# Filler matmuls on TensorE in the draining rounds of the tower pipeline and before the expert phase

A Trainium2 kernel in raw Bass, reviewed for correctness before it was run.

## The reference

~~~python
import numpy as np
import jax
import jax.numpy as jnp
def _softmax(x, axis=-1):
    return jax.nn.softmax(x, axis=axis)
def _gelu(x):
    return jax.nn.gelu(x, approximate=True)
def _silu(x):
    return jax.nn.silu(x)
def _sigmoid(x):
    return jax.nn.sigmoid(x)
def _layernorm(x, axis=-1, eps=1e-05):
    m = jnp.mean(x, axis=axis, keepdims=True)
    v = jnp.var(x, axis=axis, keepdims=True)
    return (x - m) / jnp.sqrt(v + eps)
def _scatter_add(tgt, idx, src, axis=0):
    return tgt.at[idx].add(src)
def _segment_sum(src, seg, n):
    return jax.ops.segment_sum(src, seg, n)
kernel_name = 'mk_audio_tower_d2_tok_audfeat768_r4_2b9d48'
def setup_inputs(seed: int=0):
    np.random.seed(seed)
    _w = jnp.asarray
    def _rec_inputs():
        import jax
        import jax.numpy as jnp
        _rk = jax.random.key(seed)
        x = -4.65018e-05 + 0.999886 * jax.random.normal(jax.random.fold_in(_rk, 1), (64, 256, 192), jnp.float32)
        return x
    x = _rec_inputs()
    def _L0_tok_setup():
        import jax, jax.numpy as jnp
        import numpy as np
        POOL_SIZE = 2
        STRIDE = 2
        CHANNELS = 192
        key = jax.random.key(seed)
        k1, = jax.random.split(key, 1)
        x = jax.random.normal(k1, (8, 2048, CHANNELS), dtype=jnp.float32)
        w = jnp.eye(CHANNELS, dtype=jnp.float32) * 2.0
        return {'x': x, 'w': w}
    _L0_tok_all = _L0_tok_setup()
    _L0_tok_in = {k: v for k, v in _L0_tok_all.items() if k in ('w',)}
    del _L0_tok_all
    def _L0_attn_setup():
        import jax, jax.numpy as jnp
        import numpy as np
        import math
        N_LAYER, N_EMBD, LAYER_ID = (12, 192, 0)
        B, T, C = (32, 256, N_EMBD)
        def _init_params():
            r01 = LAYER_ID / (N_LAYER - 1)
            r1a0 = 1.0 - LAYER_ID / N_LAYER
            h = np.arange(C, dtype=np.float32)
            time_decay = (-5.0 + 8.0 * (h / (C - 1)) ** (0.7 + 1.3 * r01)).astype(np.float32)
            zigzag = np.array([(i + 1) % 3 - 1 for i in range(C)], dtype=np.float32) * 0.5
            time_first = (np.ones(C, dtype=np.float32) * math.log(0.3) + zigzag).astype(np.float32)
            xlin = (np.arange(C, dtype=np.float32) / C).reshape(1, 1, C)
            time_mix_k = np.power(xlin, r1a0).astype(np.float32)
            time_mix_v = (np.power(xlin, r1a0) + 0.3 * r01).astype(np.float32)
            time_mix_r = np.power(xlin, 0.5 * r1a0).astype(np.float32)
            return (time_decay, time_first, time_mix_k, time_mix_v, time_mix_r)
        def _wkv(w, u, k, v):
            def step(carry, kv):
                p, q, o = carry
                kt, vt = kv
                no = jnp.maximum(o, u + kt)
                A = jnp.exp(o - no)
                Bc = jnp.exp(u + kt - no)
                y = (A * p + Bc * vt) / (A * q + Bc)
                no2 = jnp.maximum(w + o, kt)
                A2 = jnp.exp(w + o - no2)
                B2 = jnp.exp(kt - no2)
                return ((A2 * p + B2 * vt, A2 * q + B2, no2), y)
            b = k.shape[0]
            init = (jnp.zeros((b, C), jnp.float32), jnp.zeros((b, C), jnp.float32), jnp.full((b, C), -1e+38, jnp.float32))
            kT = jnp.swapaxes(k, 0, 1)
            vT = jnp.swapaxes(v, 0, 1)
            _, ys = jax.lax.scan(step, init, (kT, vT))
            return jnp.swapaxes(ys, 0, 1)
        key = jax.random.key(seed)
        ks = jax.random.split(key, 5)
        td, tf, tmk, tmv, tmr = _init_params()
        scale = 0.02
        return {'x': jax.random.normal(ks[0], (B, T, C), dtype=jnp.float32), 'time_decay': jnp.asarray(td), 'time_first': jnp.asarray(tf), 'time_mix_k': jnp.asarray(tmk), 'time_mix_v': jnp.asarray(tmv), 'time_mix_r': jnp.asarray(tmr), 'Wk': jax.random.normal(ks[1], (C, C), dtype=jnp.float32) * scale, 'Wv': jax.random.normal(ks[2], (C, C), dtype=jnp.float32) * scale, 'Wr': jax.random.normal(ks[3], (C, C), dtype=jnp.float32) * scale, 'Wo': jax.random.normal(ks[4], (C, C), dtype=jnp.float32) * scale}
    _L0_attn_all = _L0_attn_setup()
    _L0_attn_in = {k: v for k, v in _L0_attn_all.items() if k in ('time_decay', 'time_first', 'time_mix_k', 'time_mix_v', 'time_mix_r', 'Wk', 'Wv', 'Wr', 'Wo')}
    del _L0_attn_all
    def _L0_ffn_setup():
        import jax, jax.numpy as jnp
        import numpy as np
        B, S, D_IN, D_HID, D_OUT = (32, 128, 192, 768, 192)
        key = jax.random.key(seed)
        k1, k2, k3, k4 = jax.random.split(key, 4)
        init_k = float(np.sqrt(1.0 / D_IN))
        init_k2 = float(np.sqrt(1.0 / D_HID))
        x = jax.random.normal(k1, (B, S, D_IN), dtype=jnp.float32)
        in_weight = jax.random.uniform(k2, (D_HID, D_IN), dtype=jnp.float32, minval=-init_k, maxval=init_k)
        in_bias = jax.random.uniform(k3, (D_HID,), dtype=jnp.float32, minval=-init_k, maxval=init_k)
        out_weight = jax.random.uniform(k4, (D_HID, D_OUT), dtype=jnp.float32, minval=-init_k2, maxval=init_k2)
        return {'x': x, 'in_weight': in_weight, 'in_bias': in_bias, 'out_weight': out_weight}
    _L0_ffn_all = _L0_ffn_setup()
    _L0_ffn_in = {k: v for k, v in _L0_ffn_all.items() if k in ('in_weight', 'in_bias', 'out_weight')}
    del _L0_ffn_all
    def _L1_attn_setup():
        import jax, jax.numpy as jnp
        import numpy as np
        NHEAD = 12
        EPS = 1e-05
        def layernorm_nobias(x, gamma):
            mu = jnp.mean(x, axis=-1, keepdims=True)
            var = jnp.var(x, axis=-1, keepdims=True)
            return (x - mu) * jax.lax.rsqrt(var + EPS) * gamma
        key = jax.random.key(seed)
        ks = jax.random.split(key, 10)
        b, l, d = (4, 512, 192)
        s = d ** (-0.5)
        return {'x': jax.random.normal(ks[0], (b, l, d), jnp.float32), 'Wq': jax.random.normal(ks[1], (d, d), jnp.float32) * s, 'Wk': jax.random.normal(ks[2], (d, d), jnp.float32) * s, 'bk': jax.random.normal(ks[3], (d,), jnp.float32) * 0.02, 'Wv': jax.random.normal(ks[4], (d, d), jnp.float32) * s, 'bv': jax.random.normal(ks[5], (d,), jnp.float32) * 0.02, 'gq': jnp.ones((d,), jnp.float32), 'gk': jnp.ones((d,), jnp.float32), 'Wo': jax.random.normal(ks[6], (d, d), jnp.float32) * s, 'bo': jnp.zeros((d,), jnp.float32)}
    _L1_attn_all = _L1_attn_setup()
    _L1_attn_in = {k: v for k, v in _L1_attn_all.items() if k in ('Wq', 'Wk', 'bk', 'Wv', 'bv', 'gq', 'gk', 'Wo', 'bo')}
    del _L1_attn_all
    def _L1_ffn_setup():
        import jax, jax.numpy as jnp
        import numpy as np
        E, C, F, K = (8, 192, 768, 2)
        key = jax.random.key(seed)
        k0, k1, k2, k3 = jax.random.split(key, 4)
        B, T = (8, 512)
        return {'x': jax.random.normal(k0, (B, T, C), jnp.float32), 'router_w': jax.random.normal(k1, (E, C), jnp.float32) * 0.02, 'w1': jax.random.normal(k2, (E, C, F), jnp.float32) * 0.02, 'b1': jnp.zeros((E, F), jnp.float32), 'w2': jax.random.normal(k3, (E, F, C), jnp.float32) * 0.02, 'b2': jnp.zeros((E, C), jnp.float32)}
    _L1_ffn_all = _L1_ffn_setup()
    _L1_ffn_in = {k: v for k, v in _L1_ffn_all.items() if k in ('router_w', 'w1', 'b1', 'w2', 'b2')}
    del _L1_ffn_all
    return {'x': x, 'L0_tok_w': _L0_tok_in['w'], 'L0_attn_time_decay': _L0_attn_in['time_decay'], 'L0_attn_time_first': _L0_attn_in['time_first'], 'L0_attn_time_mix_k': _L0_attn_in['time_mix_k'], 'L0_attn_time_mix_v': _L0_attn_in['time_mix_v'], 'L0_attn_time_mix_r': _L0_attn_in['time_mix_r'], 'L0_attn_Wk': _L0_attn_in['Wk'], 'L0_attn_Wv': _L0_attn_in['Wv'], 'L0_attn_Wr': _L0_attn_in['Wr'], 'L0_attn_Wo': _L0_attn_in['Wo'], 'L0_ffn_in_weight': _L0_ffn_in['in_weight'], 'L0_ffn_in_bias': _L0_ffn_in['in_bias'], 'L0_ffn_out_weight': _L0_ffn_in['out_weight'], 'L1_attn_Wq': _L1_attn_in['Wq'], 'L1_attn_Wk': _L1_attn_in['Wk'], 'L1_attn_bk': _L1_attn_in['bk'], 'L1_attn_Wv': _L1_attn_in['Wv'], 'L1_attn_bv': _L1_attn_in['bv'], 'L1_attn_gq': _L1_attn_in['gq'], 'L1_attn_gk': _L1_attn_in['gk'], 'L1_attn_Wo': _L1_attn_in['Wo'], 'L1_attn_bo': _L1_attn_in['bo'], 'L1_ffn_router_w': _L1_ffn_in['router_w'], 'L1_ffn_w1': _L1_ffn_in['w1'], 'L1_ffn_b1': _L1_ffn_in['b1'], 'L1_ffn_w2': _L1_ffn_in['w2'], 'L1_ffn_b2': _L1_ffn_in['b2']}
def reference(x, L0_tok_w, L0_attn_time_decay, L0_attn_time_first, L0_attn_time_mix_k, L0_attn_time_mix_v, L0_attn_time_mix_r, L0_attn_Wk, L0_attn_Wv, L0_attn_Wr, L0_attn_Wo, L0_ffn_in_weight, L0_ffn_in_bias, L0_ffn_out_weight, L1_attn_Wq, L1_attn_Wk, L1_attn_bk, L1_attn_Wv, L1_attn_bv, L1_attn_gq, L1_attn_gk, L1_attn_Wo, L1_attn_bo, L1_ffn_router_w, L1_ffn_w1, L1_ffn_b1, L1_ffn_w2, L1_ffn_b2):
    import jax
    import jax.numpy as jnp
    def _L0_tok_ref(x, w):
        import jax, jax.numpy as jnp
        import numpy as np
        POOL_SIZE = 2
        STRIDE = 2
        CHANNELS = 192
        B, S, C = x.shape
        n_windows = (S - POOL_SIZE) // STRIDE + 1
        window = jnp.stack([x[:, i::STRIDE, :][:, :n_windows, :] for i in range(POOL_SIZE)], axis=2)
        scores = jnp.einsum('bnpc,cd->bnpd', window, w)
        weights = jax.nn.softmax(scores, axis=2)
        return jnp.sum(weights * window, axis=2)
    def _L0_attn_ref(x, time_decay, time_first, time_mix_k, time_mix_v, time_mix_r, Wk, Wv, Wr, Wo):
        import jax, jax.numpy as jnp
        import numpy as np
        import math
        N_LAYER, N_EMBD, LAYER_ID = (12, 192, 0)
        B, T, C = (32, 256, N_EMBD)
        def _init_params():
            r01 = LAYER_ID / (N_LAYER - 1)
            r1a0 = 1.0 - LAYER_ID / N_LAYER
            h = np.arange(C, dtype=np.float32)
            time_decay = (-5.0 + 8.0 * (h / (C - 1)) ** (0.7 + 1.3 * r01)).astype(np.float32)
            zigzag = np.array([(i + 1) % 3 - 1 for i in range(C)], dtype=np.float32) * 0.5
            time_first = (np.ones(C, dtype=np.float32) * math.log(0.3) + zigzag).astype(np.float32)
            xlin = (np.arange(C, dtype=np.float32) / C).reshape(1, 1, C)
            time_mix_k = np.power(xlin, r1a0).astype(np.float32)
            time_mix_v = (np.power(xlin, r1a0) + 0.3 * r01).astype(np.float32)
            time_mix_r = np.power(xlin, 0.5 * r1a0).astype(np.float32)
            return (time_decay, time_first, time_mix_k, time_mix_v, time_mix_r)
        def _wkv(w, u, k, v):
            def step(carry, kv):
                p, q, o = carry
                kt, vt = kv
                no = jnp.maximum(o, u + kt)
                A = jnp.exp(o - no)
                Bc = jnp.exp(u + kt - no)
                y = (A * p + Bc * vt) / (A * q + Bc)
                no2 = jnp.maximum(w + o, kt)
                A2 = jnp.exp(w + o - no2)
                B2 = jnp.exp(kt - no2)
                return ((A2 * p + B2 * vt, A2 * q + B2, no2), y)
            b = k.shape[0]
            init = (jnp.zeros((b, C), jnp.float32), jnp.zeros((b, C), jnp.float32), jnp.full((b, C), -1e+38, jnp.float32))
            kT = jnp.swapaxes(k, 0, 1)
            vT = jnp.swapaxes(v, 0, 1)
            _, ys = jax.lax.scan(step, init, (kT, vT))
            return jnp.swapaxes(ys, 0, 1)
        xx = jnp.pad(x, ((0, 0), (1, 0), (0, 0)))[:, :-1, :]
        xk = x * time_mix_k + xx * (1.0 - time_mix_k)
        xv = x * time_mix_v + xx * (1.0 - time_mix_v)
        xr = x * time_mix_r + xx * (1.0 - time_mix_r)
        k = jnp.einsum('btc,oc->bto', xk, Wk)
        v = jnp.einsum('btc,oc->bto', xv, Wv)
        r = jnp.einsum('btc,oc->bto', xr, Wr)
        sr = jax.nn.sigmoid(r)
        y = _wkv(time_decay, time_first, k, v)
        return jnp.einsum('btc,oc->bto', sr * y, Wo)
    def _L0_ffn_ref(x, in_weight, in_bias, out_weight):
        import jax, jax.numpy as jnp
        import numpy as np
        B, S, D_IN, D_HID, D_OUT = (32, 128, 192, 768, 192)
        lead = x.shape[:-1]
        xt = x.reshape(-1, in_weight.shape[1])
        h = jax.nn.gelu(jnp.einsum('td,hd->th', xt, in_weight) + in_bias, approximate=False)
        out = jnp.einsum('th,ho->to', h, out_weight)
        return out.reshape(*lead, out_weight.shape[1])
    def _L1_attn_ref(x, Wq, Wk, bk, Wv, bv, gq, gk, Wo, bo):
        import jax, jax.numpy as jnp
        import numpy as np
        NHEAD = 12
        EPS = 1e-05
        def layernorm_nobias(x, gamma):
            mu = jnp.mean(x, axis=-1, keepdims=True)
            var = jnp.var(x, axis=-1, keepdims=True)
            return (x - mu) * jax.lax.rsqrt(var + EPS) * gamma
        b, l, d = x.shape
        n = NHEAD
        hd = d // n
        scale = hd ** (-0.5)
        q = layernorm_nobias(x @ Wq.T, gq)
        k = layernorm_nobias(x @ Wk.T + bk, gk)
        v = x @ Wv.T + bv
        q = q.reshape(b, l, n, hd).transpose(0, 2, 1, 3)
        k = k.reshape(b, l, n, hd).transpose(0, 2, 1, 3)
        v = v.reshape(b, l, n, hd).transpose(0, 2, 1, 3)
        scores = jnp.einsum('bnqd,bnkd->bnqk', q, k) * scale
        attn = jax.nn.softmax(scores, axis=-2)
        o = jnp.einsum('bnqk,bnkd->bnqd', attn, v)
        o = o.transpose(0, 2, 1, 3).reshape(b, l, d)
        return o @ Wo.T + bo + x
    def _L1_ffn_ref(x, router_w, w1, b1, w2, b2):
        import jax, jax.numpy as jnp
        import numpy as np
        E, C, F, K = (8, 192, 768, 2)
        B, T, Cc = x.shape
        flat = x.reshape(-1, Cc)
        logits = flat @ router_w.T
        probs = jax.nn.softmax(logits.astype(jnp.float32), axis=-1)
        top_w, top_i = jax.lax.top_k(probs, K)
        top_w = (top_w / top_w.sum(-1, keepdims=True)).astype(x.dtype)
        out = jnp.zeros_like(flat)
        for e in range(E):
            w_e = jnp.sum(top_w * (top_i == e), axis=-1)[:, None]
            h = jax.nn.gelu(flat @ w1[e] + b1[e], approximate=False)
            out = out + w_e * (h @ w2[e] + b2[e])
        return out.reshape(B, T, Cc)
    h = _L0_tok_ref(x, L0_tok_w)
    h = h + _L0_attn_ref(_layernorm(h, axis=-1), L0_attn_time_decay, L0_attn_time_first, L0_attn_time_mix_k, L0_attn_time_mix_v, L0_attn_time_mix_r, L0_attn_Wk, L0_attn_Wv, L0_attn_Wr, L0_attn_Wo)
    h = h + _L0_ffn_ref(_layernorm(h, axis=-1), L0_ffn_in_weight, L0_ffn_in_bias, L0_ffn_out_weight)
    h = h + _L1_attn_ref(_layernorm(h, axis=-1), L1_attn_Wq, L1_attn_Wk, L1_attn_bk, L1_attn_Wv, L1_attn_bv, L1_attn_gq, L1_attn_gk, L1_attn_Wo, L1_attn_bo)
    h = h + _L1_ffn_ref(_layernorm(h, axis=-1), L1_ffn_router_w, L1_ffn_w1, L1_ffn_b1, L1_ffn_w2, L1_ffn_b2)
    return h
_drawn_inputs = setup_inputs
def setup_inputs(seed=0):
    import zlib
    import numpy as np
    out = dict(_drawn_inputs(seed))
    spreads = {'L1_attn_gq': (1.0, 0.6),
     'L1_attn_gk': (1.0, 0.6),
     'L1_attn_bo': (0.0, 0.1),
     'L1_ffn_b1': (0.0, 0.721),
     'L1_ffn_b2': (0.0, 0.1)}
    factors = {'L0_attn_time_first': 8.0,
     'L0_attn_time_mix_k': 8.0,
     'L0_attn_time_mix_v': 4.777,
     'L0_attn_time_mix_r': 8.0,
     'L0_attn_Wk': 8.0,
     'L0_attn_Wr': 8.0,
     'L0_ffn_in_bias': 2.733,
     'L1_attn_bk': 8.0,
     'L1_attn_bv': 4.352}
    for name, (base, spread) in spreads.items():
        noise = np.random.default_rng([zlib.crc32(name.encode()), seed]).standard_normal(out[name].shape)
        drawn = base * np.exp(spread * noise) if base else spread * noise
        out[name] = jnp.asarray(drawn.astype(out[name].dtype))
    for name, factor in factors.items():
        out[name] = (out[name] * factor).astype(out[name].dtype)
    return out
~~~

## The kernel before

This version passed the check below.

Parts that the change does not touch are left out, as marked.

~~~python
from contextlib import ExitStack
import concourse.bass as bass
from concourse import mybir
ALU = mybir.AluOpType
ACT = mybir.ActivationFunctionType
AX = mybir.AxisListType
F32 = mybir.dt.float32
F32R = mybir.dt.float32r
BF16 = mybir.dt.bfloat16
U32 = mybir.dt.uint32
I32 = mybir.dt.int32
P = 128
EPS = 1e-5
STATE_FLOOR = -1e38
Z_CAP = 60.0
class Chain:
    def __init__(self, engine, sem, per_round):
        self.engine, self.sem, self.per_round = engine, sem, per_round
    def begin(self, r, n=0):
        self.base, self.n = r * self.per_round, n
    def link(self, ins, alone=None):
        self.n += 1
# ... lines 23 to 28 left out
def build_tower(nc, a, out):
    NB, T2, C = a["x"].shape
    T = T2 // 2
    F = a["L0_ffn_upT"].shape[1]
    E = a["L1_ffn_routerT"].shape[1]
    HEADS, HD = 12, C // 12
    KC, CL = 2, C - P
    G = 4
    NG = NB // G
    N = G * T
    FM = F // P
    HJ, HC = 4, HEADS // 4
    ET = 512
    ES = ET // P
    REGION = NB * T + ET
    NT = NB * T * 2 // ET + E - 1
    MAXT = NB * T // ET
    HB, LB = 2, 4
    CH = 128
    INFO = 8
    ROW = INFO + C + CL
    assert T == P and N == 512 and 2 * CL == P and NT > 2 * LB
    rows_in = nc.dram_tensor("expert_rows_in", (E * REGION + ET, ROW), F32).ap()
    total = out.rearrange("b p c -> (b p) c")
    b1_columns = nc.dram_tensor("b1_columns", (E * P, FM), F32).ap()
    with ExitStack() as ctx:
        def sb(name, shape, dt=F32):
            return ctx.enter_context(nc.sbuf_tensor(name, shape, dt))
        ps = ctx.enter_context(nc.psum_tensor("ps", [P, 8, 512], F32))
# ... lines 58 to 64 left out
        def sg(name, shape, dt=F32):
            return towers.enter_context(nc.sbuf_tensor(name, shape, dt))
# ... lines 67 to 79 left out
        decay = sg("decay", [P, KC * G, T])
        w_up = sg("w_up", [P, KC, F])
        b_up = sg("b_up", [P, FM])
        w_down = sg("w_down", [P, FM, C])
# ... lines 84 to 227 left out
        S = {n: ctx.enter_context(nc.semaphore(n)) for n in names}
        e_w1 = [ctx.enter_context(nc.semaphore(f"e_w1_{b}")) for b in range(HB)]
        e_w2 = [ctx.enter_context(nc.semaphore(f"e_w2_{b}")) for b in range(HB)]
        e_bias = [ctx.enter_context(nc.semaphore(f"e_bias{b}")) for b in range(LB)]
        N_LOADS, SP_LOADS = 40, 14
        W1_LOADS, BIAS_LOADS = 3, 2
        e_rows_in = [ctx.enter_context(nc.semaphore(f"e_rows_in{b}")) for b in range(LB)]
# ... lines 235 to 239 left out
        def stages(i):
            if isinstance(i, int):
                return [i - n if 0 <= i - n < NG else None for n in range(-1, 5)]
            return [i - n for n in range(-1, 5)]
        def rounds(engine, round_):
            for i in range(-1, 5):
                round_(i)
            with engine.Fori(5, NG - 1) as i:
                round_(i)
            for i in range(NG - 1, NG + 4):
                round_(i)
        def expert_steps(engine, step, first):
# ... lines 252 to 259 left out
        def shift(t, d):
            i, u = t
            i, u = i + (u + d) // LB, (u + d) % LB
            if isinstance(i, int) and not 0 <= LB * i + u < NT:
                return None
            return (i, u)
# ... lines 266 to 269 left out
        def at_least(t, n):
            return not isinstance(t[0], int) or number(t) >= n
        def chunked(w, ap):
            return [(w[:, 0], ap[0:P]), (w[:, 1], ap[CL:C])]
# ... lines 274 to 276 left out
        def _(sp):
# ... lines 278 to 295 left out
            for dst, src in loads[-4:]:
                sp.dma_start(dst, src, allow_slow_non_contiguous=True).then_inc(S["weights_in"], 16)
            assert len(loads) == SP_LOADS, len(loads)
            def load_x(g):
# ... lines 300 to 305 left out
            def keep_h(g):
                sp.wait_ge(S["a_stats"], g + 1)
                if not isinstance(g, int) or g > 0:
                    sp.wait_ge(S["hB_ready"], g)
                sp.dma_start(hA_kept[:, :, :], hA[:, :, :]).then_inc(S["h_kept"], 16)
# ... lines 311 to 315 left out
            keep_h(2)
            with sp.Fori(3, NG - 1) as i:
                load_x(i + 1)
                keep_h(i)
                store_h(i - 3)
            keep_h(NG - 1)
            store_h(NG - 4)
            store_h(NG - 3)
            store_h(NG - 2)
            sp.wait_ge(S["pad_tile_ready"], 1)
            sp.dma_start(rows_in[E * REGION:E * REGION + ET, :].rearrange("(p s) c -> p s c", s=ES),
                         pad_tile).then_inc(S["pads_stored"], 16)
            sp.wait_ge(S["pads_ready"], 1)
            for e in range(E):
                at = sp.value_load(pad_row[0:1, e:e + 1], min_val=e * REGION, max_val=(e + 1) * REGION - 2 * ET)
                for half in range(2):
                    sp.dma_start(rows_in[bass.ds(at + half * ET, ET), :].rearrange("(p s) c -> p s c", s=ES),
                                 pad_tile).then_inc(S["pads_stored"], 16)
            store_h(NG - 1)
            sp.wait_ge(S["h_stored"], 16 * NG)
            sp.wait_ge(S["scattered"], 16 * 2 * G * NG)
            sp.wait_ge(S["table_ready"], 1)
            def load_rows(t):
# ... lines 339 to 376 left out
            sp.wait_ge(S["e_added"], 16 * ES * NT)
        @block.tensor
        def _(pe):
            def transposes(src, bank):
                for t in range(G):
                    for k in range(KC):
                        last = nc.tensor.transpose(ps[:, bank + k, t * T:(t + 1) * T],
                                                   src[:, t, k * CL:k * CL + P], ident[:, :])
                return last
            def rest(n):
                return slice(CL * (1 - n), CL * (1 - n) + CL)
            def channels_out(bank, w, rhs):
                for m in range(KC):
                    nc.tensor.matmul(ps[:, bank + m, :], w[:, m, m * CL:m * CL + P], rhs[:, m * N:(m + 1) * N],
                                     start=True, stop=False)
                for m in range(KC):
                    k = 1 - m
                    last = nc.tensor.matmul(ps[:, bank + m, :], w[rest(m), k, m * CL:m * CL + P],
                                            rhs[rest(m), k * N:(k + 1) * N], start=False, stop=True)
                return last
            def tokens_out(bank, xT, w):
# ... lines 398 to 403 left out
                for n, t in tiles:
                    nc.tensor.matmul(o(n, t), x(n, t, n), w[:, n, :], start=(t == 0), stop=False)
                for n, t in tiles:
                    last = nc.tensor.matmul(o(n, t), x(n, t, 1 - n)[rest(n)], w[rest(n), 1 - n, :],
                                            start=False, stop=(t == 1))
                return last
            def a_delta(g):
                pe.wait_ge(S["x_diffed"], g + 1)
                if not isinstance(g, int) or g > 0:
                    pe.wait_ge(S["v_ready"], g)
                transposes(xt, 0).then_inc(S["dT_psum"], 1)
# ... lines 415 to 417 left out
            def a_hidden(g):
                pe.wait_ge(S["a_hn"], g + 1)
                if not isinstance(g, int) or g > 0:
                    pe.wait_ge(S["hB_ready"], g)
                transposes(hnA, 0).then_inc(S["a_hT_psum"], 1)
# ... lines 423 to 438 left out
            def b_transposes(g):
                pe.wait_ge(S["b_hn"], g + 1)
                if not isinstance(g, int) or g > 1:
                    pe.wait_ge(S["hF_ready"], G * (g - 1))
                transposes(hnB, 2).then_inc(S["b_hT_psum"], 1)
            def c_transposes(g):
                pe.wait_ge(S["c_hn"], g + 1)
                if not isinstance(g, int) or g > 0:
                    pe.wait_ge(S["exp_ready"], 2 * G * g - 1)
                transposes(hnC, 4).then_inc(S["c_hT_psum"], 1)
            def r_transposes(g, gc):
                pe.wait_ge(S["r_hn"], g + 1)
                if gc is not None:
                    pe.wait_ge(S["qkv_out"], G * gc + G)
                transposes(hnR, 4).then_inc(S["r_hT_psum"], 1)
            def b_mlp_up(g, m):
                pe.wait_ge(S["b_hT"], g + 1)
                if m >= 2:
                    pe.wait_ge(S["hid_ready"], FM * g + m - 1)
                nc.tensor.matmul(ps[:, 2 + m % 2, :], w_up[:, m % 2, m * P:(m + 1) * P], hTB[:, m % 2, :],
                                 start=True, stop=False)
                if m % 2:
                    for n in range(2):
                        q = m - 1 + n
                        nc.tensor.matmul(ps[:, 2 + n, :], w_up[rest(n), 1 - n, q * P:(q + 1) * P],
                                         hTB[rest(n), 1 - n, :], start=False,
                                         stop=True).then_inc(S["up_psum"], 1)
            def b_mlp_down(g, ts):
                pe.wait_ge(S["hid_ready"], FM * g + FM)
                for t in ts:
                    for m in range(FM):
                        last = nc.tensor.matmul(ps[:, 2 + t // 2, (t % 2) * C:(t % 2 + 1) * C],
                                                hid[:, m, t * T:(t + 1) * T], w_down[:, m, :],
                                                start=(m == 0), stop=(m == FM - 1))
                if t == G - 1:
                    last.then_inc(S["down_psum"], 1)
            def c_qkv(g, ts):
                pe.wait_ge(S["c_hT"], g + 1)
                half = C + C // 2
                def o(t, n):
                    return ps[:, 4 + 2 * (t % 2) + n, 0:half]
                for t in ts:
                    if t == 1 and (not isinstance(g, int) or g > 0):
                        pe.wait_ge(S["exp_ready"], 2 * G * g)
                    if t >= 2:
                        pe.wait_ge(S["qkv_out"], G * g + t - 1)
                    for n in range(2):
                        nc.tensor.matmul(o(t, n), hTC[:, n, t * T:(t + 1) * T], w_qkv[:, n, n, :],
                                         start=True, stop=False)
                    nc.tensor.matmul(o(t, 0)[:, C:half], ones_bf[:, :], b_qkv[:, 0:C // 2], start=False, stop=False)
                    nc.tensor.matmul(o(t, 1), ones_bf[:, :], b_qkv[:, C // 2:2 * C], start=False, stop=False)
                for t in ts:
                    for n in range(2):
                        last = nc.tensor.matmul(o(t, n), hTC[rest(n), 1 - n, t * T:(t + 1) * T],
                                                w_qkv[rest(n), 1 - n, n, :], start=False, stop=True)
                    last.then_inc(S["qkv_psum"], 1)
            def heads_transposed(bank, src, t):
                for c in range(HC):
                    last = nc.tensor.transpose(ps[:, bank, c * P:(c + 1) * P],
                                               src[:, t, HJ * c:HJ * c + HJ, :].rearrange("p h d -> p (h d)"),
                                               ident[:, :])
                return last
            def counts(groups):
                pe.wait_ge(S["base_ready"], groups)
                nc.tensor.matmul(ps[:, 7, 0:E], ones_bf[:, :], run_bf[:, :],
                                 start=True, stop=True).then_inc(S["counts_psum"], 1)
            def c_keys(g, gr):
                if gr is not None:
                    pe.wait_ge(S["slots_ready"], gr + 1)
                pe.wait_ge(S["k_norm"], g + 1)
                if isinstance(gr, int) and gr == NG - 2:
                    counts(gr + 1)
                    pe.wait_ge(S["pads_ready"], 1)
                for t in range(G):
                    heads_transposed(4 + t, kpad, t).then_inc(S["kT_psum"], 1)
            def c_queries(g, t, gb=None):
                if t == 0:
                    pe.wait_ge(S["q_norm"], g + 1)
                    pe.wait_ge(S["kT_ready"], G * g + G)
                else:
                    pe.wait_ge(S["qT_ready"], G * g + t)
                    if gb is not None:
                        pe.wait_ge(S["hC_ready"], gb + 1)
                heads_transposed(7 if t == 0 else 3, qpad, t).then_inc(S["qT_psum"], 1)
            def c_scores(g, t, half):
                if half == 0:
                    pe.wait_ge(S["qT_ready"], G * g + t + 1)
                if t == 0:
                    pe.wait_ge(S["kT_ready"], G * g + G)
                else:
                    pe.wait_ge(S["exp_ready"], 2 * (G * g + t - 1) + half + 1)
                for c in range(HC):
                    for j in (2 * half, 2 * half + 1):
                        rows, heads = slice(32 * j, 32 * j + 32), slice(c * P, (c + 1) * P)
                        last = nc.tensor.matmul(ps[:, 4 + j, heads], kT[rows, t, heads], qT[rows, t % 2, heads],
                                                start=True, stop=True)
                last.then_inc(S["scores_psum"], 1)
            def c_values(g, t, gb):
                pe.wait_ge(S["vpad_ready"], G * g + t + 1)
                if t == 0 and gb is not None:
                    pe.wait_ge(S["hC_ready"], gb + 1)
                if t > 0:
                    pe.wait_ge(S["oT_ready"], G * g + t)
                for pairs in (range(0, 4), range(4, HEADS // 2)):
                    for odd in range(2):
                        for n in pairs:
                            rows = 32 * (n % 4)
                            last = nc.tensor.matmul(ps[rows:rows + 32, 2, n // 4 * P:(n // 4 + 1) * P],
                                                    vpad[:, t % 2, n, 32 * odd:32 * odd + 32],
                                                    probs[:, t % 2, 2 * n + odd, :],
                                                    start=(odd == 0), stop=(odd == 1))
                last.then_inc(S["oT_psum"], 1)
            def c_project(g, t):
                pe.wait_ge(S["oT_ready"], G * g + t + 1)
                if t == 0:
                    pe.wait_ge(S["qT_ready"], G * g + G)
                else:
                    pe.wait_ge(S["hF_ready"], G * g + t)
                for c, rows in enumerate((P, C - P + 1)):
                    last = nc.tensor.matmul(ps[:, 3, 0:C], oT[0:rows, t % 2, c, :], w_ao[0:rows, c, :],
                                            start=(c == 0), stop=(c == 1))
                last.then_inc(S["aproj_psum"], 1)
            def r_logits(g):
                pe.wait_ge(S["r_hT"], g + 1)
                for k, rows in enumerate((slice(0, P), rest(0))):
                    for t in range(G):
                        last = nc.tensor.matmul(ps[:, 6, t * E:(t + 1) * E], hTC[rows, k, t * T:(t + 1) * T],
                                                w_router[rows, k, :], start=(k == 0 and t == 0),
                                                stop=(k == KC - 1 and t == G - 1))
                last.then_inc(S["logits_psum"], 1)
            def r_places(g):
                pe.wait_ge(S["picked_ready"], g + 1)
                if not isinstance(g, int) or g > 0:
                    pe.wait_ge(S["base_ready"], g)
                def all_of(ap, n):
                    return ap.rearrange("p (o e) -> p o e", o=1).to_broadcast([P, n, E])
                place3 = ps[:, 7, 0:G * E].rearrange("p (t e) -> p t e", e=E)
                nc.tensor.matmul(place3, before[:, :], picked[:, :, :], start=True, stop=False)
                nc.tensor.matmul(place3, ones_bf[:, :], all_of(run_bf[:, :], G), start=False, stop=False)
                for t in range(G - 1):
                    last = nc.tensor.matmul(place3[:, t + 1:G, :], ones_bf[:, :], all_of(picked[:, t, :], G - 1 - t),
                                            start=False, stop=(t == G - 2))
                last.then_inc(S["place_psum"], 1)
            def round_(i):
                gn, ga, gb, gc, gr, gs = stages(i)
                if gs is not None: r_places(gs)
                if gc is not None: b_mlp_up(gc, 4)
                if gc is not None: b_mlp_up(gc, 5)
                if gr is not None: c_keys(gr, gs)
                if gc is not None: b_mlp_down(gc, (0,))
                if gr is not None: c_queries(gr, 0)
                if gc is not None: b_mlp_down(gc, (1,))
                if gr is not None: c_scores(gr, 0, 0)
                if gc is not None: b_mlp_down(gc, (2,))
                if gc is not None: b_mlp_down(gc, (3,))
                if gr is not None: c_scores(gr, 0, 1)
                if gb is not None: a_project(gb, ga)
                if gr is not None: c_queries(gr, 1, gc)
                if gr is not None: c_scores(gr, 1, 0)
                if ga is not None: a_hidden(ga)
                if gr is not None: c_scores(gr, 1, 1)
                if gr is not None: c_queries(gr, 2, gc)
                if gr is not None: c_values(gr, 0, gc)
                if gr is not None: c_scores(gr, 2, 0)
                if ga is not None: a_r(ga)
                if gr is not None: c_scores(gr, 2, 1)
                if gr is not None: c_queries(gr, 3, gc)
                if ga is not None: a_k(ga)
                if gr is not None: c_values(gr, 1, gc)
                if gr is not None: c_scores(gr, 3, 0)
                if gr is not None: c_project(gr, 0)
                if gr is not None: c_scores(gr, 3, 1)
                if gr is not None: c_project(gr, 1)
                if ga is not None: a_v(ga)
                if gr is not None: c_values(gr, 2, gc)
                if gc is not None: c_transposes(gc)
                if gn is not None: a_delta(gn)
                if gr is not None: c_project(gr, 2)
                if gr is not None: c_values(gr, 3, gc)
                if gr is not None: c_project(gr, 3)
                if gc is not None: c_qkv(gc, (0, 1))
                if gb is not None: b_transposes(gb)
                if gc is not None: c_qkv(gc, (2, 3))
                if gn is not None: a_scores(gn)
                if gb is not None: b_mlp_up(gb, 0)
                if gr is not None: r_transposes(gr, gc)
                if gb is not None: b_mlp_up(gb, 1)
                if gr is not None: r_logits(gr)
                if gb is not None: b_mlp_up(gb, 2)
                if gb is not None: b_mlp_up(gb, 3)
            pe.wait_ge(S["weights_in"], 16 * N_LOADS)
            pe.wait_ge(S["pool_consts"], 1)
            pe.wait_ge(S["dve_consts"], 1)
            pe.wait_ge(S["b1_in"], 16)
            nc.tensor.transpose(ps[0:P, 7, 0:E * FM], b1_rows,
                                ident[0:E * FM, 0:E * FM]).then_inc(S["b1_psum"], 1)
            pe.wait_ge(S["b1_ready"], 1)
            rounds(pe, round_)
            pe.wait_ge(S["slots_ready"], NG)
            counts(NG)
            def e_transposes(t):
                j, u = number(t), t[1]
                pe.wait_ge(e_rows_in[u], (t[0] + 1) * 16)
                if at_least(t, 1):
                    pe.wait_ge(S["x_low"], j)
                    pe.wait_ge(S["e_hid"], FM * (j - 1) + 4)
                for s in range(ES):
                    for k in range(2):
                        last = nc.tensor.transpose(ps[:, 2 + k, s * P:(s + 1) * P],
                                                   ex[u][:, s, INFO + k * CH:INFO + (k + 1) * CH], ident[:, :])
                last.then_inc(S["e_xT_psum"], 1)
            def e_up(t):
                j, b = number(t), t[1] % HB
                pe.wait_ge(S["x_low"], j + 1)
                pe.wait_ge(S["w_high"], j + 1)
                pe.wait_ge(S["w_low"], j + 1)
                if at_least(t, 1):
                    pe.wait_ge(S["e_hid"], FM * j)
                for m in range(FM):
                    if m >= 4:
                        pe.wait_ge(S["e_hid"], FM * j + m - 3)
                    f = slice(m * P, (m + 1) * P)
                    terms = [(w1_hi[b][:, 0, f], x_hl[b][:, 0, :]), (w1_hi[b][:, 1, f], x_hl[b][:, 1, :]),
                             (w1_hi[b][:, 0, f], x_lo[b][:, :]), (w1_lo[b][:, 0, f], x_hl[b][:, 0, :]),
                             (w1_lo[b][:, 1, f], x_hl[b][:, 1, :])]
                    for n, (w, x) in enumerate(terms):
                        last = nc.tensor.matmul(ps[:, m % 4, :], w, x, start=(n == 0), stop=(n == len(terms) - 1))
                    last.then_inc(S["e_up_psum"], 1)
            def e_down(t):
                j, b = number(t), t[1] % HB
                pe.wait_ge(S["e_hid"], FM * j + FM)
                pe.wait_ge(S["e_hid_low"], FM * j + FM)
                pe.wait_ge(S["w2_split"], j + 1)
                if at_least(t, 1):
                    pe.wait_ge(S["e_y"], j)
                for s in range(ES):
                    q = slice(s * P, (s + 1) * P)
                    for m in range(FM):
                        nc.tensor.matmul(ps[:, 4 + s, 0:2 * C], h_hi[b][:, m, q], w2_hl[b][:, m, :],
                                         start=(m == 0), stop=False)
                        last = nc.tensor.matmul(ps[:, 4 + s, 0:C], h_lo[b][:, m, q], w2_hl[b][:, m, 0:C],
                                                start=False, stop=(m == FM - 1))
                last.then_inc(S["e_down_psum"], 1)
            def e_step(t):
                if shift(t, 1):
                    e_up(shift(t, 1))
                if shift(t, 2):
                    e_transposes(shift(t, 2))
                if shift(t, 0):
                    e_down(t)
            expert_steps(pe, e_step, -2)
        @block.scalar
        def _(act):
            def two(bank, rows, cols):
                return ps[0:rows, bank:bank + 2, 0:cols]
            def normalise(dst, src, scale, bias, ts):
                for n, t in enumerate(ts):
                    last = nc.scalar.activation(dst(n), src(n), ACT.Identity, bias=bias[:, t:t + 1],
                                                scale=scale[:, t:t + 1])
                return last
            def ln_out(g, name, dst, src, scale, bias):
                act.wait_ge(S[f"{name}_rstd"], g + 1)
                normalise(lambda t: dst[:, t, :], lambda t: src[:, t, :], scale, bias,
                          range(G)).then_inc(S[f"{name}_hn"], 1)
            def r_out(g):
                if not isinstance(g, int) or g > 0:
                    act.wait_ge(S["scattered"], 16 * 2 * G * g)
                ln_out(g, "r", hnR, resC, rstdR, shiftR)
            def c_residual(g):
                act.wait_ge(S["c_rstd"], g + 1)
                if not isinstance(g, int) or g > 0:
                    act.wait_ge(S["r_hn"], g)
                    act.wait_ge(S["h_stored"], 16 * g)
                normalise(lambda t: resC[:, t, :], lambda t: hC[:, t, :], twiceC, shiftC,
                          range(G)).then_inc(S["res_ready"], 1)
            def heads(ap):
                return ap.rearrange("p (h d) -> p h d", d=HD)
            def c_k_norm(g):
                act.wait_ge(S["qk_rstd"], g + 1)
                normalise(lambda t: kpad[:, t, :, 0:HD], lambda t: heads(qk[:, t, 1, :]), rstd_qk, shift_qk,
                          range(1, 2 * G, 2)).then_inc(S["k_norm"], 1)
            def c_q_norm(g):
                act.wait_ge(S["qk_rstd"], g + 1)
                normalise(lambda t: qpad[:, t, :, 0:HD], lambda t: heads(qk[:, t, 0, :]), rstd_qk, shift_qk,
                          range(0, 2 * G, 2)).then_inc(S["q_norm"], 1)
            def a_delta(g):
                act.wait_ge(S["dT_psum"], g + 1)
                nc.scalar.activation(dT.rearrange("p (k n) -> p k n", k=KC), two(0, P, N),
                                     ACT.Copy).then_inc(S["dT_ready"], 1)
            def a_scores(g):
                act.wait_ge(S["tok_psum"], g + 1)
                nc.scalar.activation(tanh_d.rearrange("p (h t) c -> p h (t c)", h=2), two(0, P, 2 * C),
                                     ACT.Tanh, scale=0.5).then_inc(S["tanh_ready"], 1)
            def a_hidden(g):
                act.wait_ge(S["a_hT_psum"], g + 1)
                nc.scalar.activation(hTA[:, :, 1:T + 1],
                                     two(0, P, N).rearrange("p k (g t) -> p (k g) t", t=T),
                                     ACT.Copy).then_inc(S["a_hT"], 1)
            def a_gate(g):
                act.wait_ge(S["r_psum"], g + 1)
                nc.scalar.activation(tanh_r[:, :].rearrange("p (k n) -> p k n", k=KC), two(0, P, N),
                                     ACT.Tanh, scale=0.5).then_inc(S["tanh_r_ready"], 1)
            def a_kv(g, name, dst):
                act.wait_ge(S[f"{name}_psum"], g + 1)
                nc.scalar.activation(dst[:, :].rearrange("p (k n) -> p k n", k=KC), two(0, P, N),
                                     ACT.Copy).then_inc(S[f"{name}_ready"], 1)
            def a_keep_exp(g):
                act.wait_ge(S["keep_arg"], g + 1)
                nc.scalar.activation(keep[:, :, 1:T], keep[:, :, 1:T], ACT.Exp).then_inc(S["keep_ready"], 1)
            def a_take_exp(g):
                act.wait_ge(S["take_arg"], g + 1)
                nc.scalar.activation(take, take, ACT.Exp).then_inc(S["take_ready"], 1)
            def a_z_exp(g):
                act.wait_ge(S["z_ready"], g + 1)
                nc.scalar.activation(z_s, z_s, ACT.Exp).then_inc(S["zexp_ready"], 1)
            def transposed(g, name, dst, bank):
                act.wait_ge(S[f"{name}_hT_psum"], g + 1)
                nc.scalar.activation(dst[:, :, :], two(bank, P, N), ACT.Copy).then_inc(S[f"{name}_hT"], 1)
            def b_gelu(g, m):
                act.wait_ge(S["up_psum"], FM * g + m + 1)
                nc.scalar.activation(hid[:, m, :], ps[:, 2 + m % 2, :], ACT.Gelu,
                                     bias=b_up[:, m:m + 1]).then_inc(S["hid_ready"], 1)
            def c_qkv(g, t):
                act.wait_ge(S["qkv_psum"], G * g + t + 1)
                if not isinstance(g, int) or g > 0:
                    act.wait_ge(S["vpad_ready"], G * (g - 1) + t + 1)
                bank = 4 + 2 * (t % 2)
                nc.scalar.activation(qk[:, t, :, :], two(bank, P, C), ACT.Copy)
                nc.scalar.activation(v_s[:, t, :].rearrange("p (two c) -> p two c", two=2),
                                     ps[:, bank:bank + 2, C:C + C // 2], ACT.Copy).then_inc(S["qkv_out"], 1)
            def c_queries(g, t):
                act.wait_ge(S["qT_psum"], G * g + t + 1)
                nc.scalar.activation(qT[:, t % 2, :], queries_bank(t), ACT.Copy).then_inc(S["qT_ready"], 1)
            def c_exps(g, t, half):
                act.wait_ge(S["max_ready"], 2 * (G * g + t) + half + 1)
                for j in (2 * half, 2 * half + 1):
# ... lines 775 to 787 left out
            def r_gap(g):
                act.wait_ge(S["gap_ready"], g + 1)
                if not isinstance(g, int) or g > 0:
                    act.wait_ge(S["scattered"], 16 * 2 * G * g)
                nc.scalar.activation(rowR[:, :, 0], gap[:, :], ACT.Tanh, scale=-0.5).then_inc(S["egap_ready"], 1)
# ... lines 793 to 841 left out
            loads = [
                *chunked(w_up, a["L0_ffn_upT"]),
                (b_up[:, :], a["L0_ffn_bias"]),
                (w_down[:, :, :], a["L0_ffn_out_weight"].rearrange("(m p) n -> p m n", p=P)),
# ... lines 846 to 861 left out
            for dst, src in gaps:
                act.dma_start(dst, src, allow_slow_non_contiguous=True).then_inc(S["weights_in"], 16)
            n_gam = len(gaps)
            bv = row(a["L1_attn_bv"]).to_broadcast([P, C])
# ... lines 866 to 915 left out
        def _(pool):
# ... lines 917 to 961 left out
            def r_tokens(g):
                tokens.begin(g)
                if not isinstance(g, int) or g > 0:
                    pool.wait_ge(S["scattered"], 16 * 2 * G * g)
                    stand_alone(pool)
# ... lines 967 to 969 left out
            def r_scatter(g):
                pool.wait_ge(S["slots_ready"], g + 1)
                pool.wait_ge(S["r_twice"], g + 1)
                if isinstance(g, int) and g == NG - 1:
                    pool.wait_ge(S["pads_stored"], 16 * (2 * E + 1))
                stand_alone(pool)
# ... lines 976 to 981 left out
            def round_(i):
                _, ga, gb, gc, gr, gs = stages(i)
                if gs is not None: r_tokens(gs)
                if ga is not None: rstd(ga, "a", rstdA[:, :], shiftA[:, :], mvA, G)
                if gc is not None: rstd(gc, "c", rstdC[:, :], shiftC[:, :], mvC, G)
                if gs is not None: r_count(gs)
                if gs is not None: r_scatter(gs)
                if gb is not None: rstd(gb, "b", rstdB[:, :], shiftB[:, :], mvB, G)
                if gr is not None: rstd(gr, "r", rstdR[:, :], shiftR[:, :], mvR, G)
# ... lines 991 to 1018 left out
        def _(dve):
# ... lines 1020 to 1074 left out
            def a_tokens(g):
                dve.wait_ge(S["tanh_ready"], g + 1)
                if not isinstance(g, int) or g > 0:
                    dve.wait_ge(S["h_kept"], 16 * g)
                tok.begin(g)
# ... lines 1080 to 1095 left out
            M = KC * N
# ... lines 1097 to 1186 left out
            def c_max(g, t, half):
                dve.wait_ge(S["scores_psum"], 2 * (G * g + t) + half + 1)
                nc.vector.tensor_reduce(nmax[:, t, 2 * half:2 * half + 2, :],
                                        ps[:, 4 + 2 * half:6 + 2 * half, 0:HC * P]
                                        .rearrange("p j (c q) -> p j c q", q=P),
                                        AX.X, ALU.max, negate=True).then_inc(S["max_ready"], 1)
            def c_values(g, t):
                vch.begin(g, t)
# ... lines 1195 to 1222 left out
            def pad_fill():
                table.begin(0)
                link = table.link
                dve.wait_ge(S["a_stats"], NG)
                link(nc.vector.memset(pad_tile, 0.0))
                nc.vector.tensor_copy(pad_tile[:, :, 4], pad_token[:, :]).then_inc(S["pad_tile_ready"], 1)
# ... lines 1229 to 1233 left out
            def r_pick(g):
                if isinstance(g, int) and g == NG - 2:
                    pad_fill()
                link = route.link
# ... lines 1238 to 1246 left out
                nc.vector.tensor_tensor(gap[:, :], top8[:, :, 1], top8[:, :, 0],
                                        ALU.subtract).then_inc(S["gap_ready"], 1)
                if not isinstance(g, int) or g > 0:
                    dve.wait_ge(S["scattered"], 16 * 2 * G * g)
                link(nc.vector.tensor_copy(rowR[:, :, 2:4], top_i[:, :, 0:2]))
# ... lines 1252 to 1255 left out
                link(last)
                if not isinstance(g, int) or g > 0:
                    dve.wait_ge(S["base_ready"], g)
                nc.vector.tensor_tensor(picked[:, :, :], hot[:, 0, :, :], hot[:, 1, :, :],
                                        ALU.add).then_inc(S["picked_ready"], 1)
            def r_place(g):
# ... lines 1262 to 1275 left out
                route.end()
                if isinstance(g, int) and g == NG - 2:
                    pad_rows()
            def round_(i):
# ... lines 1280 to 1346 left out
            dve.sem_inc(S["table_ready"], 1)
            dve.wait_ge(S["scattered"], 16 * 2 * G * NG)
            dve.wait_ge(S["h_stored"], 16 * NG)
            table.end()
            exp_chain = Chain(dve, S["d_exp"], 4)
# ... lines 1352 to 1414 left out
def kernel(**inputs):
# ... lines 1416 to 1445 left out
    for name, v in laid.items():
        v = _np.ascontiguousarray(v)
        arrays[f"in_{name}"] = v
        args[name] = nc.dram_tensor(f"in_{name}", v.shape, _mybir.dt.from_np(v.dtype), kind="ExternalInput").ap()
    B, T2, C = w["x"].shape
    out = nc.dram_tensor("out_0", (B, T2 // 2, C), _mybir.dt.float32, kind="ExternalOutput").ap()
# ... lines 1452 to 1454 left out
~~~

## The change

The change keeps TensorE busy where the pipeline drains, so that its clock does not fall back to the cold rate before the expert matmuls. A helper `dense(n)` issues `n` full 128x128x512 matmuls from the resident `w_up` weights into PSUM bank 0 and discards the result. It is called at points in rounds `i >= NG` where TensorE would wait on other engines. Fourteen more matmuls cover the gap between the final `counts(NG)` and the first expert transposes.

~~~diff
--- before.py
+++ after.py
@@ -578,13 +578,19 @@
                 for t in range(G - 1):
                     last = nc.tensor.matmul(place3[:, t + 1:G, :], ones_bf[:, :], all_of(picked[:, t, :], G - 1 - t),
                                             start=False, stop=(t == G - 2))
                 last.then_inc(S["place_psum"], 1)
+            def dense(n):
+                for _ in range(n):
+                    nc.tensor.matmul(ps[:, 0, :], w_up[:, 0, 0:P], w_up[:, 1, 0:N], start=True, stop=True)
             def round_(i):
                 gn, ga, gb, gc, gr, gs = stages(i)
+                late = isinstance(i, int) and i >= NG
+                if late and gs is not None: dense(2)
                 if gs is not None: r_places(gs)
                 if gc is not None: b_mlp_up(gc, 4)
                 if gc is not None: b_mlp_up(gc, 5)
+                if late and gr is not None: dense(1)
                 if gr is not None: c_keys(gr, gs)
                 if gc is not None: b_mlp_down(gc, (0,))
                 if gr is not None: c_queries(gr, 0)
                 if gc is not None: b_mlp_down(gc, (1,))
@@ -598,13 +604,15 @@
                 if ga is not None: a_hidden(ga)
                 if gr is not None: c_scores(gr, 1, 1)
                 if gr is not None: c_queries(gr, 2, gc)
                 if gr is not None: c_values(gr, 0, gc)
+                if late and gr is not None: dense(1)
                 if gr is not None: c_scores(gr, 2, 0)
                 if ga is not None: a_r(ga)
                 if gr is not None: c_scores(gr, 2, 1)
                 if gr is not None: c_queries(gr, 3, gc)
                 if ga is not None: a_k(ga)
+                if late and gr is not None: dense(3)
                 if gr is not None: c_values(gr, 1, gc)
                 if gr is not None: c_scores(gr, 3, 0)
                 if gr is not None: c_project(gr, 0)
                 if gr is not None: c_scores(gr, 3, 1)
@@ -620,10 +628,12 @@
                 if gb is not None: b_transposes(gb)
                 if gc is not None: c_qkv(gc, (2, 3))
                 if gn is not None: a_scores(gn)
                 if gb is not None: b_mlp_up(gb, 0)
+                if late and gr is not None: dense(2)
                 if gr is not None: r_transposes(gr, gc)
                 if gb is not None: b_mlp_up(gb, 1)
+                if late and gr is not None: dense(1)
                 if gr is not None: r_logits(gr)
                 if gb is not None: b_mlp_up(gb, 2)
                 if gb is not None: b_mlp_up(gb, 3)
             pe.wait_ge(S["weights_in"], 16 * N_LOADS)
@@ -635,8 +645,9 @@
             pe.wait_ge(S["b1_ready"], 1)
             rounds(pe, round_)
             pe.wait_ge(S["slots_ready"], NG)
             counts(NG)
+            dense(14)
             def e_transposes(t):
                 j, u = number(t), t[1]
                 pe.wait_ge(e_rows_in[u], (t[0] + 1) * 16)
                 if at_least(t, 1):
~~~

## The check

The check is the build for the chip, then a run in the instruction-level simulator with its race detector on. The run must end, and the outputs must be finite and agree with the reference within bounds. The ways it can end:

A. it passes
B. a data race: two accesses to the same memory (SBUF, PSUM or DRAM) that nothing orders, a PSUM bank conflict among them
C. a semaphore race: a wait that different increments can meet, or an increment or clear that is not ordered with a wait and can change what the wait sees
D. deadlock or hang: instructions wait on each other for ever, whether the build finds the cycle, the simulator stops, or the run times out
E. NaN or inf turns up in an output or on the way
F. wrong values: finite, but they differ from the reference by more than the check allows
G. a read of memory that was never written or still holds another tile's data, or an access out of bounds
H. the build refuses the kernel: no space, an operand or instruction that the hardware rules do not allow, or a check of the builder such as low-precision accumulation
I. the chip stops the program with an error

## The review, before the run

**Trips.** NB=64 and G=4 give NG=16. `late` holds only for the unrolled rounds 16 to 19, since the `Fori` index is not an `int`. The stages (gb, gc, gr, gs) are (15,14,13,12), (-,15,14,13), (-,-,15,14) and (-,-,-,15). The filler counts are 10, 10, 10 and 2, then 14 after `counts(NG)`.

**Shapes and values.** The operands are `w_up[:, 0, 0:P]` and `w_up[:, 1, 0:N]`, with F=768 >= 512. The output is 128x512 fp32, exactly one bank. `chunked` fills both halves on all 128 partitions, and `weights_in` is awaited before `rounds`. The product is finite and nobody reads it.

**Semaphores.** `dense` neither waits nor increments, so no count changes and no new deadlock or semaphore race arises.

**Accumulation groups.** Each filler is `start=True, stop=True` in bank 0. No call site lies inside an open bank 0 group. `counts`, `r_places` and `r_logits` use banks 6 and 7.

**Bank 0, start of round 16.** The last user is `a_v(15)`, copied out by ScalarE in `a_kv`. The usual guard, the `v_ready` wait in `a_delta`, is absent because gn is None in round 15. TensorE does later wait in round 15 on ScalarE results such as `qkv_out`, `b_hn` and `hid_ready`. If those follow the v copy in ScalarE's order, as the pipeline suggests, the read is covered.

**Bank 0, middle of round 16.** `a_project(15)` appears to fill bank 0, and VectorE drains it under `hB_ready`. The direct guard was in `a_hidden`, which does not run because ga is None. The next filler follows `c_values(13, 0)`, which waits for `vpad_ready` and `hC_ready`. It is safe only if VectorE drains `a_project` before that vpad work, which is likely but not visible. If it is not, this is a same-bank conflict, which the Trainium skill's PSUM page describes as an error the chip does not arbitrate. From `b_transposes(15)` on, the `b_hn` wait should cover the read.

**Bank 0, expert phase.** `e_up` writes banks 0 to 3 from the same engine in order, so it is safe against `dense(14)`.

**Lifetime of `w_up`.** This is the place that deserves the least trust. `w_up = sg(...)` is entered on `towers`, a separate stack from `ctx`. The evident purpose of a second stack is to close it and give its SBUF to the expert buffers (`ex`, w1, w2 and their split copies). Before this change the last read of `w_up` was `b_mlp_up(15, 5)` in round 17.

The hand-over visible on the SP queue is `h_stored`, `scattered` and `table_ready`. The table needs the final `counts_psum`, so that chain covers everything TensorE issued up to `counts(NG)`. The 32 fillers inside the rounds are therefore covered.

`dense(14)` comes after `counts(NG)` and signals nothing. TensorE's next increment is `e_xT_psum`, which itself needs `e_rows_in`. The first row and weight loads cannot be waiting for it without a cycle. So TensorE may still be reading `w_up` while a DMA, or an engine splitting fresh weights, writes the same bytes. The fillers are meant to occupy exactly the time in which those loads land.

`w_up` takes 6144 bytes per partition and is allocated early in the tower stack. The expert row and weight buffers are tens of KiB and plausibly start at the same base. The four `ex` tiles alone take about 17 KB (4 x 4 x 264 x 4 bytes). The overlap becomes harmless only if those bytes fall on buffers first written after TensorE's expert work, such as `h_hi`. The omitted allocation lines leave that open.

**Numerics.** Outputs can change only if a real bank or buffer is clobbered. The fillers' own result is never used, so a late `w_up` read cannot corrupt an output by itself. An ordering check would still report it.

Chances: A 36%, B 55%, C 1%, D 1%, E 1%, F 2%, G 2%, H 1%, I 1%.

Forecast: B.

## The result

The version failed with a data race.

~~~text
RaceCondition: Single-core race (core 0)
WRITE(w2_raw0) without proper synchronization with prior op READ(w_up) which is PE instruction #4353, but this WRITE is only synchronized with PE instructions through #4339. The current op is SDMA packets on HWDGE queue of SP (qSPDynamicHW) engines 0,1,2,3,4,5,6,7,8,9,10,11,12,13,14,15 (#84 on engine 0).
Prior Instruction I-3539 :  PE Matmult out=[dt.float32@ps_set:[[4096, 128], [1, 512]]] in=[dt.float32@w_up_set+768:[[1536, 128], [1, 512]], dt.float32@w_up_set:[[1536, 128], [1, 128]]] start_tensor_calc=True stop_tensor_calc=True tile_size=(128, 128) tile_position=(0, 0) 
Current Instruction I-341 :  SP DMACopy out=[dt.float32@w2_raw0_set:[[1152, 128], [192, 6], [1, 192]], R64[SP_bcreg0_lo:SP_bcreg0_hi]] in=[dt.float32@in_L1_ffn_w2_set:R[SP_tmp_339][[192, 128], [24576, 6], [1, 192]], R64[SP_bcreg0_lo:SP_bcreg0_hi]] queue=qSPDynamicHW mode=Copy oob_is_err=True cce_op=AluOpType.bypass single_packet=False ant_dge_precooked=True  update:S[e_w2_0]+=16
~~~

## The repair

A later version passed the same check. Against the failing version:

~~~diff
--- before.py
+++ after.py
@@ -640,19 +640,20 @@
             pe.wait_ge(S["pool_consts"], 1)
             pe.wait_ge(S["dve_consts"], 1)
             pe.wait_ge(S["b1_in"], 16)
             nc.tensor.transpose(ps[0:P, 7, 0:E * FM], b1_rows,
                                 ident[0:E * FM, 0:E * FM]).then_inc(S["b1_psum"], 1)
             pe.wait_ge(S["b1_ready"], 1)
             rounds(pe, round_)
             pe.wait_ge(S["slots_ready"], NG)
             counts(NG)
-            dense(14)
+            for _ in range(56):
+                nc.tensor.matmul(ps[:, 0, 0:P], ident[:, :], ident[:, :], start=True, stop=True)
             def e_transposes(t):
                 j, u = number(t), t[1]
                 pe.wait_ge(e_rows_in[u], (t[0] + 1) * 16)
                 if at_least(t, 1):
                     pe.wait_ge(S["x_low"], j)
                     pe.wait_ge(S["e_hid"], FM * (j - 1) + 4)
                 for s in range(ES):
                     for k in range(2):
                         last = nc.tensor.transpose(ps[:, 2 + k, s * P:(s + 1) * P],
~~~

## Why

**The fault.** `dense(14)` stands after `counts(NG)` in TensorE's program. Each of its matmuls reads `w_up[:, 0, 0:P]` and `w_up[:, 1, 0:N]`. `w_up` is allocated by `sg`, which enters it on `towers`, while `sb` enters tensors on `ctx`. The tool pairs `READ(w_up)` with `WRITE(w2_raw0)`, so by its account the tower's weights and an expert weight buffer share SBUF bytes.

**What was ordered.** Before the change, the last read of `w_up` was `b_mlp_up(15, 5)` in round 17, because NG is 16 and `gc` is `i - 2`. `counts(NG)` came later in TensorE order, and its matmul increments `counts_psum`. SP waits for `h_stored`, `scattered` and `table_ready` before the expert loads. The links from `counts_psum` to `table_ready` are in omitted lines. The tool's "only synchronized with PE instructions through #4339" fits a chain that ends at that matmul.

**What was not ordered.** No semaphore operation stands inside or after `dense(14)` until `e_transposes`, which waits on `e_rows_in` and later increments `e_xT_psum`. The message names PE instruction #4353, and 4353 - 4339 = 14. That is the number of fillers, which fits #4339 being the `counts(NG)` matmul and #4340 to #4353 the fillers, at one number each.

The printed operands agree. `w_up_set+768` with 512 columns is `w_up[:, 1, 0:N]`, since F is 768. `w_up_set` with 128 columns is `w_up[:, 0, 0:P]`. The output is 512 columns of `ps`. The SP DMA into `w2_raw0`, which increments `e_w2_0`, may therefore land while TensorE is still reading those bytes.

**The fillers inside the rounds.** Rounds 16, 17 and 18 hold ten each and round 19 holds two, 32 in all. They read the same tensor but precede `counts(NG)` in TensorE's order, so the existing chain covers them.

**The repair.** It replaces `dense(14)` with 56 matmuls of `ident` by `ident` into `ps[:, 0, 0:P]`. After `counts(NG)` nothing reads `w_up`, so the last read is again ahead of the matmul that SP is ordered behind. `ident` cannot have been given up at that point, because `e_transposes` uses it throughout the expert phase.

This removes the unordered access and does not merely hide it. No wait was added, so the expert loads may still start while the fillers run. The count 56 x 128 = 7168 equals 14 x 512, so the streamed columns are unchanged. That arithmetic concerns how long TensorE is kept busy and has no part in the cure.

The `late` fillers and the body of `dense` are untouched, and the repaired version passes. The bank 0 writes in rounds 16 to 19 therefore did not trip the detector.

**Not settled.** The exact bytes shared by `w_up` and `w2_raw0` are not shown. Neither is whether other expert buffers overlap `w_up`; the tool reports one pair. Keeping `dense(14)` with an increment on its last matmul and a wait on SP before the loads should also order the two, but the loads would then wait for the filler. That variant was not run.

## On a chip

On a chip this particular race should not change the output, so in effect only the checker objects. A filler might multiply a mixture of old and new bytes, but its product goes to bank 0, where `e_up` overwrites it with `start=(n == 0)` before anyone reads it, and the useful reads of `w_up` are over by then. This rests on the code and on the accumulate-flag rule in the Trainium skill's PSUM page; no chip run is shown.

## The review in hindsight

The review was right about the letter and the place. The deciding step was to look at the stack on which `w_up` is allocated and then ask which signal follows its new last read: "`dense(14)` comes after `counts(NG)` and signals nothing." It also separated the 32 covered fillers from the 14 uncovered ones, which the tool's difference of 14 bears out.

One step was stronger than the printed code supports: "The first row and weight loads cannot be waiting for it without a cycle." This holds for the rows, because `e_transposes` waits on `e_rows_in` before it can increment `e_xT_psum`. The printed code does not establish it for the weights. The first transposes need only rows, and `w2_split` is first awaited in `e_down`. As far as the printed code shows, SP could have held the `w2` load behind `e_xT_psum` without a cycle, and that would have covered the fillers. The buffer that raced was a weight buffer, so the argument did not exclude the safe case there; the omitted load lines decided it.

The bank 0 suspicion in round 16 was marked likely safe, and the passing repair, which keeps those fillers, agrees.

## What to carry to other kernels

Work whose result is thrown away still reads its operands, and it can lengthen their lifetime. When adding filler instructions, find the last signal by which a later phase learns that an operand's memory is free, and check that every new read precedes that signal in its engine's order and that the signal fires on completion of the work before it. Where the filler must run after it, look for an operand that the later phase still needs unchanged, as the repair does with `ident`, and check that nothing writes it while the filler may run.
